# A change to a kernel

A Trainium2 kernel in raw Bass. Each change is traced through the code before it is run; then its result is given, and at the end why.

## The inputs

From the reference program:

~~~python
kernel_name = 'mk_seq_preln_d2_jaxref_r8_1499e8'
~~~

The reference program's inputs, by name, type and shape:

~~~text
L0_attn_hidden_states: float32 [4, 1024, 128]
L0_attn_wq: float32 [128, 128]
L0_attn_bq: float32 [128]
L0_attn_wk: float32 [128, 128]
L0_attn_bk: float32 [128]
L0_attn_wv: float32 [128, 128]
L0_attn_bv: float32 [128]
L0_attn_wo: float32 [128, 128]
L0_attn_bo: float32 [128]
L0_attn_wfq: float32 [128, 128]
L0_attn_bfq: float32 [128]
L0_attn_wfg: float32 [128, 128]
L0_attn_bfg: float32 [128]
L0_attn_up: float32 [16, 1, 8]
L0_attn_uz: float32 [16, 1, 8]
L0_ffn_gate_w: float32 [64, 128]
L0_ffn_gate_b: float32 [64]
L0_ffn_w1: float32 [64, 88, 128]
L0_ffn_w2: float32 [64, 128, 88]
L0_ffn_w3: float32 [64, 88, 128]
L0_ffn_ws1: float32 [176, 128]
L0_ffn_ws2: float32 [128, 176]
L0_ffn_ws3: float32 [176, 128]
L1_attn_ln1_g: float32 [128]
L1_attn_ln1_b: float32 [128]
L1_attn_wq: float32 [128, 128]
L1_attn_wk: float32 [128, 128]
L1_attn_wv: float32 [128, 128]
L1_attn_wo: float32 [128, 128]
L1_attn_bo: float32 [128]
L1_attn_ln2_g: float32 [128]
L1_attn_ln2_b: float32 [128]
L1_attn_w_ff1: float32 [128, 512]
L1_attn_b_ff1: float32 [512]
L1_attn_w_ff2: float32 [512, 128]
L1_attn_b_ff2: float32 [128]
L1_attn_w_d: float32 [128, 128]
L1_attn_b_d: float32 [128]
L1_ffn_router_w: float32 [8, 128]
L1_ffn_gate_w: float32 [8, 128, 256]
L1_ffn_gate_b: float32 [8, 256]
L1_ffn_up_w: float32 [8, 128, 256]
L1_ffn_up_b: float32 [8, 256]
L1_ffn_down_w: float32 [8, 256, 128]
L1_ffn_down_b: float32 [8, 128]
~~~

## The kernel

This version passes the check below. Parts that the changes do not touch are left out, as marked.

~~~python
from contextlib import ExitStack
import concourse.bass as bass
from concourse import mybir
F32 = mybir.dt.float32
F32R = mybir.dt.float32r
BF16 = mybir.dt.bfloat16
I32 = mybir.dt.int32
U32 = mybir.dt.uint32
ALU = mybir.AluOpType
ACT = mybir.ActivationFunctionType
X_AXIS = mybir.AxisListType.X
P = 128
D = 128
B, S = 4, 1024
NT = B * S // P
TB = S // P
H0, DH0 = 16, 8
GH = 4
# ... lines 19 to 21 left out
START = 1
def stand_alone(eng):
    eng.nop(nofuse=True)
class Steps:
    def __init__(self, eng, sem, base=0, alone=False):
        self.eng, self.sem, self.base, self.alone, self.n = eng, sem, base, alone, 0
    def done(self, ins):
        ins.then_inc(self.sem, 1)
        self.n += 1
    def settle(self):
        self.eng.wait_ge(self.sem, self.base + self.n)
        if self.alone:
            stand_alone(self.eng)
    def do(self, ins):
        self.done(ins)
        self.settle()
def project_batches(nc, t, sem, ps):
    ctx = ExitStack()
    with ctx:
        def sb(name, shape, dt=F32):
            return ctx.enter_context(nc.sbuf_tensor(name, shape, dt))
# ... lines 43 to 49 left out
        mv = sb("mv", [P, TB, 2])
# ... lines 51 to 53 left out
        xT = sb("xT", [P, S])
# ... lines 55 to 60 left out
        g2 = sb("g2", [P, TB, H0])
        g3 = sb("g3", [P, TB, H0])
        X, qkv, gco = t["X"], t["qkv"], t["gco"]
        loaded, own, rst, trd, act, pe = (sem(n) for n in (
            "p1_loaded", "p1_dve_steps", "p1_rstd_ready", "p1_xn_ready", "p1_act_steps", "p1_pe_steps"))
        tok, evac = sem("p1_qkv_ready"), sem("p1_qkv_taken")
        halfs = sem("p1_half_ready")
        block = ctx.enter_context(nc.Block())
# ... lines 69 to 85 left out
        DVE_STEPS = TB + 11
        ACT_STEPS = 2 + 1 + 2 + 1
        PE_STEPS = 5
        @block.gpsimd
        def _(pool):
            pool.memset(half[:], -0.5).then_inc(halfs, 1)
            pool.wait_ge(halfs, 1)
            with pool.Fori(0, B) as b:
                pool.wait_ge(own, 3 + b * DVE_STEPS + TB + 2)
                pool.tensor_tensor(rstd[:], rstd[:], half[:], ALU.pow).then_inc(rst, 1)
# ... lines 96 to 186 left out
def attend(nc, t, sem, ps):
    ctx = ExitStack()
    with ctx:
        def sb(name, shape, dt=F32):
            return ctx.enter_context(nc.sbuf_tensor(name, shape, dt))
        STEPS = 16
# ... lines 193 to 203 left out
        mx, rowmax = sb("mx", [P, TB, GH, 2]), sb("rowmax", [P, TB, GH])
# ... lines 205 to 218 left out
        block = ctx.enter_context(nc.Block())
# ... lines 220 to 225 left out
        FIRST = sorted(halves(0, "Q", 0) + halves(0, "K", 0) + maxima(0.1, 0) + halves(5.2, "Q", 1)
                       + halves(7.4, "K", 1), key=lambda x: x[0])
# ... lines 228 to 240 left out
        NF, NE = len(FIRST), len(batch_events(False))
# ... lines 242 to 255 left out
        def _(sp):
            for counter in (tp_full, pv_done, tp_free, p_ready, half_copied, qk_copied):
                sp.sem_inc(counter, START)
            sp.dma_start(kconst[:], t["kconst"]).then_inc(ld, 16)
            sp.wait_ge(init, INIT)
            rows = t["ybuf"].rearrange("(p n) d -> p (n d)", p=P)
            n = rows.shape[1] // zeros.shape[1]
            for i in range(n):
                sp.dma_start(rows[:, bass.ts(i, zeros.shape[1])], zeros[:]).then_inc(zeroed, 16)
            sp.wait_ge(zeroed, 16 * n)
# ... lines 266 to 326 left out
        def _(e):
            def turned(b, kind, u, c):
                return START + (b * NG + u) * 4 + (2 if kind == "K" else 0) + c + 1
            def event(b, ev, n):
                _, kind, u, at = ev.events[n]
                bank = ev.bank(n)
# ... lines 333 to 351 left out
                else:
# ... lines 353 to 356 left out
                    src = {"Q": qrow, "K": krow, "M": mrow}[kind]
# ... lines 358 to 362 left out
            def score_step(b, n):
                g, hf, kt, pair = n // 32, n // 16 % 2, n // 2 % 8, n % 2
# ... lines 365 to 372 left out
            def values_step(b, k):
                g, hf, kt = k // STEPS, k // 8 % 2, k % 8
# ... lines 375 to 402 left out
            first = Events(FIRST)
# ... lines 404 to 409 left out
        def _(a):
            def operands(b, ev, n):
                _, kind, u, c = ev.events[n]
                bank, half = ev.bank(n), slice(c * 512, (c + 1) * 512)
# ... lines 414 to 438 left out
            first = Events(FIRST)
# ... lines 440 to 449 left out
        def _(dve):
# ... lines 451 to 455 left out
            def event(b, ev, n):
                _, kind, u, at = ev.events[n]
                bank = ev.bank(n)
# ... lines 459 to 470 left out
                if kind == "C":
                    v = bank[:].rearrange("p (i h r) -> p i h r", i=4, h=GH)
                    dve.reciprocal(rden[:, u % 2], v[:, :, :, DH0]).then_inc(dve_c, 1)
# ... lines 474 to 477 left out
                    dve.tensor_tensor(o, v[:, :, :, 0:DH0],
                                      rden[:, u % 2].unsqueeze(3).broadcast_to([P, 4, GH, DH0]),
                                      ALU.mult).then_inc(tp_free, 1)
                elif kind == "X":
                    h, i, c = at
                    dve.reduce_max(mx[:, i, h, c:c + 1], bank[:], X_AXIS).then_inc(tp_free, 1)
                else:
                    q = qT[u % NG][:, at * 512:(at + 1) * 512]
                    dve.tensor_tensor(q, f32(q), bank[:], ALU.add).then_inc(tp_free, 1)
# ... lines 487 to 490 left out
            first = Events(FIRST)
            for n in range(NF):
                event(0, first, n)
            with dve.Fori(0, B - 1) as b:
                batch(b, False)
            batch(B - 1, True)
CH = 4
NC = NT // CH
E0, K0, CAP, I0 = 64, 6, 64, 88
SI = 2 * I0
ROW = 2 * D
N_TOK = B * S
def chunks(eng, body):
    body(0, 0, True, False)
    with eng.Fori(0, NC // 2 - 1) as c2:
# ... lines 506 to 511 stand in the diff
    s.do(dve.tensor_tensor(tmp[:, 1, :], stats[:, :, 2], stats[:, :, 5], ALU.add))
    s.done(dve.tensor_scalar(mv[:, 0, :], mv[:, 0, :], 0.5, None, ALU.mult))
    s.done(dve.tensor_scalar(tmp[:, 1, :], tmp[:, 1, :], 1.0 / D, EPS, ALU.mult, ALU.add))
    s.do(dve.scalar_tensor_tensor(out=tmp[:, 0, :], in0=tmp[:, 0, :], scalar=0.25, in1=tmp[:, 0, :],
                                  op0=ALU.mult, op1=ALU.mult))
    s.do(dve.tensor_tensor(mv[:, 1, :], tmp[:, 0, :], tmp[:, 1, :], ALU.add))
STATS_STEPS = 7
def output_projection(nc, t, sem, ps):
    ctx = ExitStack()
    with ctx:
        def sb(name, shape, dt=F32):
            return ctx.enter_context(nc.sbuf_tensor(name, shape, dt))
# ... lines 524 to 527 left out
        X, att, mv = t["X"], t["att"], t["mv"]
        loaded, biased, taken, turned, turned_sb, proj, added, own, varr = (sem("p3_" + n) for n in (
            "loaded", "x_biased", "ctx_taken", "turned", "turned_copied", "projected", "added",
            "dve_steps", "var_ready"))
        block = ctx.enter_context(nc.Block())
        @block.sync
        def _(sp):
            for counter in (turned, added):
                sp.sem_inc(counter, START)
            sp.dma_start(wo[:], t["wo"]).then_inc(loaded, 16)
            sp.dma_start(bo[:], t["bo"].partition_broadcast(P)).then_inc(loaded, 16)
        @block.gpsimd
        def _(pool):
            pool.wait_ge(loaded, 32)
            with pool.Fori(0, NC) as c:
                pool.tensor_tensor(X[:, bass.ds(c * CH, CH), :], X[:, bass.ds(c * CH, CH), :],
                                   bo[:].unsqueeze(1).broadcast_to([P, CH, D]), ALU.add).then_inc(biased, 1)
            pool.wait_ge(own, STATS_STEPS)
            pool.tensor_tensor(mv[:, 1, :], mv[:, 1, :], t["neg_half"][:, 0:NT], ALU.pow).then_inc(varr, 1)
            pool.wait_ge(varr, 1)
        @block.scalar
        def _(a):
            with a.Fori(0, NC // 2) as c2:
                for i in range(2):
                    c = 2 * c2 + i
                    a.wait_ge(turned, START + c)
                    a.activation(ctile[:, i, :, :], att[:, bass.ds(c * CH, CH), :], ACT.Copy).then_inc(taken, 1)
                    a.wait_ge(turned, START + c + 1)
                    a.activation(cT[:, i, :], ps[i][:], ACT.Copy).then_inc(turned_sb, 1)
        @block.tensor
        def _(e):
            e.wait_ge(loaded, 32)
            with e.Fori(0, NC // 2) as c2:
                for i in range(2):
# ... lines 562 to 564 left out
                        last = e.transpose(ps[i][:, k * P:(k + 1) * P], ctile[:, i, k, :], t["ident"][:])
                    last.then_inc(turned, 1)
                    e.wait_ge(turned_sb, c + 1)
# ... lines 568 to 573 left out
        def _(dve):
            with dve.Fori(0, NC // 2) as c2:
                for i in range(2):
# ... lines 577 to 579 left out
                    xc = X[:, bass.ds(c * CH, CH), :]
                    dve.tensor_tensor(xc, xc, ps[2 + i][:].rearrange("p (k d) -> p k d", k=CH),
                                      ALU.add).then_inc(added, 1)
                    dve.wait_ge(added, START + c + 1)
                    for k in range(CH):
                        dve.bn_stats(stats[:, c * CH + k, :], X[:, c * CH + k, :]).then_inc(t["stat_sem"], 1)
            dve.wait_ge(t["stat_sem"], NT)
            finish_stats(dve, Steps(dve, own), stats, mv, tmp, NT)
def gate_and_shared(nc, t, sem, ps):
    ctx = ExitStack()
    with ctx:
        def sb(name, shape, dt=F32):
            return ctx.enter_context(nc.sbuf_tensor(name, shape, dt))
        gw, gb = sb("gw", [P, E0]), sb("gb", [P, E0])
        ws1, ws3 = sb("ws1", [P, SI]), sb("ws3", [P, SI])
        ws2 = sb("ws2", [I0, 2, D])
        tokv = sb("tokv", [P, NT])
        xrow = sb("xrow", [P, 2, CH, ROW])
        xnT = sb("xnT", [P, 2, CH * P])
        mx, den = sb("gmx", [P, 2, CH]), sb("gden", [P, 2, CH])
        sc = sb("gsc", [P, CH, E0])
        sel, rep, mask = sb("sel", [P, CH, E0]), sb("rep", [P, CH, E0]), sb("mask", [P, CH, E0])
        top = sb("top", [P, CH, 8])
        keyrow = sb("keyrow", [P, CH, E0])
        zero = sb("gzero", [P, E0])
        silu = sb("silu", [I0, 2 * CH * P])
        hid = sb("hid", [I0, 2, 2 * CH * P])
        X, mv, keys = t["X"], t["mv"], t["keys"]
        (loaded, norm, turned, turned_sb, up, sil, hrd, down, gat, ex, own, kt, stored, ysum) = (
            sem("p4_" + n) for n in ("loaded", "x_normed", "turned", "turned_copied", "up_done", "silu_done",
                                     "hidden_ready", "down_done", "gate_done", "exp_done", "dve_steps",
                                     "keys_turned", "rows_stored", "z_added"))
        block = ctx.enter_context(nc.Block())
        rows = t["rows"].rearrange("(c k p) r -> c p k r", k=CH, p=P)
        DVE_STEPS = 9 + 3 * CH
# ... lines 615 to 621 stand in the diff
                sp.dma_start(dst, t[src]).then_inc(loaded, 16)
            sp.dma_start(gb[:], t["gate_b0"].partition_broadcast(P)).then_inc(loaded, 16)
            with sp.Fori(0, NC // 2) as c2:
                for i in range(2):
                    c = 2 * c2 + i
                    sp.wait_ge(own, FIRST + (c + 1) * DVE_STEPS)
                    sp.dma_start(rows[c], xrow[:, i, :, :]).then_inc(stored, 16)
# ... lines 629 to 731 stand in the diff
        def sb(name, shape, dt=F32):
            return ctx.enter_context(nc.sbuf_tensor(name, shape, dt))
        half = N_TOK // 2
        fold = sb("fold", [P, half])
        work = sb("work", [P, half])
        first = sb("firstk", [P, CAP])
        both = sb("bothk", [E0, 2 * CAP])
        both2 = sb("bothk2", [E0, 2 * CAP])
        found = sb("found", [E0, CAP])
        keys, slotv = t["keys"], t["slotv"]
        own, turned = sem("p5_dve_steps"), sem("p5_turned")
        block = ctx.enter_context(nc.Block())
        @block.vector
        def _(dve):
            s = Steps(dve, own)
            s.done(dve.tensor_copy(fold[0:E0, :], keys[:, 0:half]))
            s.do(dve.tensor_copy(fold[E0:P, :], keys[:, half:N_TOK]))
            def largest(out, a, b):
                for r in range(CAP // 8):
                    s.do(dve.max(out[:, r * 8:(r + 1) * 8], a[:]))
                    s.do(dve.match_replace(b[:], out[:, r * 8:(r + 1) * 8], a[:], 0.0))
                    a, b = b, a
            largest(first, fold, work)
# ... lines 755 to 757 left out
            dve.wait_ge(turned, 1)
# ... lines 759 to 761 left out
            s.do(dve.tensor_scalar(t["tok"][:], slotv[:], -1.0, float(N_TOK), ALU.mult, ALU.add))
            s.do(dve.tensor_scalar(t["gidx"][:], t["tok"][:], float(N_TOK - 1), None, ALU.min))
            s.do(dve.tensor_scalar(t["full"][:], slotv[:], 0.0, None, ALU.is_gt))
            t["pick_steps"] = s.n
        @block.tensor
        def _(e):
            e.wait_ge(own, t["pick_steps"] - 5)
            e.transpose(ps[0][0:CAP, 0:E0], found[:], t["ident"][0:E0, 0:E0]).then_inc(turned, 1)
def routed_experts(nc, t, sem, ps):
    ctx = ExitStack()
    with ctx:
        def sb(name, shape, dt=F32):
            return ctx.enter_context(nc.sbuf_tensor(name, shape, dt))
        GT = 4
        NGR = E0 // 2 // GT
        EG = 2 * GT
        w1 = sb("w1b", [P, 2, EG * I0])
        w3 = sb("w3b", [P, 2, EG * I0])
        w2 = sb("w2b", [I0, 2, EG * D])
        xg = [sb(f"xg{i}", [P, GT, ROW]) for i in range(2)]
        sidx = [sb(f"sidx{i}", [P, GT], I32) for i in range(2)]
        didx = [sb(f"didx{i}", [P, GT], I32) for i in range(2)]
# ... lines 784 to 812 stand in the diff
                    pool.indirect_dma_start(
# ... lines 814 to 899 stand in the diff
KSCALE = DH1 ** -0.25
# ... lines 901 to 912 stand in the diff
    for n in ("gate7", "up7"):
        w[n + "_high"], w[n + "_low"] = sb(n + "h", [P, E1, F1], F32R), sb(n + "l", [P, E1, F1], F32R)
    w["down7"] = sb("down7", [P, E1, NF, D])
    w["loaded"], w["split_high"], w["split"] = (sem("w7_" + n) for n in ("loaded", "high_parts", "low_parts"))
    def load(sp):
        for dst, n in (("gate7", "gate_w1"), ("up7", "up_w1")):
            sp.dma_start(w[dst][:], t[n].rearrange("e d f -> d e f")).then_inc(w["loaded"], 16)
        sp.dma_start(w["down7"][:].rearrange("p e n d -> p (e n) d"),
                     t["down_w1"].rearrange("e (n p) d -> p (e n) d", p=P)).then_inc(w["loaded"], 16)
    def split(pool):
        pool.wait_ge(w["loaded"], 48)
# ... lines 924 to 926 left out
        for n in ("gate7", "up7"):
            pool.tensor_tensor(w[n + "_low"][:], w[n][:], w[n + "_high"][:].bitcast(F32), ALU.subtract)\
# ... lines 929 to 932 left out
def combine(nc, t, sem, ps):
    ctx = ExitStack()
    with ctx:
        def sb(name, shape, dt=F32):
            return ctx.enter_context(nc.sbuf_tensor(name, shape, dt))
        YB = 4
        yk = sb("yk", [P, YB, CH, K0 * D])
        ysum = sb("ysumt", [P, CH, D])
        stats, tmp = sb("stats7", [P, NT, 6]), sb("tmp7", [P, 2, NT])
        X, XO, mv = t["X"], t["XO"], t["mv"]
        ld = [sem(f"p7_rows_loaded_{i}") for i in range(YB)]
        summed, added, stat, own, var1, nrm = (sem("p7_" + n) for n in (
            "summed", "added", "stats", "dve_steps", "rstd_ready", "normed"))
        block = ctx.enter_context(nc.Block())
        y = t["ybuf"].rearrange("(c k p s) d -> c p k (s d)", k=CH, p=P, s=K0)
        @block.sync
        def _(sp):
            sp.sem_inc(summed, START)
# ... lines 951 to 961 left out
        def _(pool):
            rstd_of(pool, t, own, STATS_STEPS, var1)
            rstd_of(pool, t, own, 2 * STATS_STEPS, var1)
            pool.wait_ge(var1, 2)
        @block.vector
        def _(dve):
            with dve.Fori(0, NC // YB) as c4:
                for i in range(YB):
# ... lines 970 to 976 left out
                    xc = X[:, bass.ds(c * CH, CH), :]
                    dve.tensor_tensor(xc, xc, ysum[:], ALU.add).then_inc(added, 1)
                    dve.wait_ge(added, c + 1)
                    for k in range(CH):
                        dve.bn_stats(stats[:, c * CH + k, :], X[:, c * CH + k, :]).then_inc(stat, 1)
# ... lines 982 to 984 left out
            with dve.Fori(0, NC) as c:
                normalise_chunk(dve, XO[:, bass.ds(c * CH, CH), :], X, mv, c).then_inc(nrm, 1)
# ... lines 987 to 991 left out
def linear_attention(nc, t, sem, ps):
    ctx = ExitStack()
    with ctx:
        def sb(name, shape, dt=F32):
            return ctx.enter_context(nc.sbuf_tensor(name, shape, dt))
        CB = TB // CH
# ... lines 998 to 1011 left out
        XO, mv = t["XO"], t["mv"]
        ld, own, nrm, act, pe, biased, stat, rst, own2 = (sem("p8_" + n) for n in (
            "loaded", "dve_steps", "normed", "act_steps", "pe_steps", "xo_biased", "stats", "rstd_ready",
            "stat_steps"))
        block = ctx.enter_context(nc.Block())
        DVE_STEPS, ACT_STEPS, PE_STEPS = 6 * CB + 5 + 2, 4 * CB + 1 + 2, 4 * CB + 4
        @block.sync
        def _(sp):
            for dst, n in ((wk[:], "l1_wk"), (wqv[:, 0:D], "l1_wq"), (wqv[:, D:2 * D], "l1_wv"),
                           (wo[:], "l1_wo"), (block32[:], "block32")):
                sp.dma_start(dst, t[n]).then_inc(ld, 16)
            sp.dma_start(bo[:], t["l1_bo"].partition_broadcast(P)).then_inc(ld, 16)
            for i, n in enumerate(("ln1_g", "ln1_b")):
                sp.dma_start(lncol[:, i:i + 1], t[n].rearrange("(p a) -> p a", a=1)).then_inc(ld, 16)
        LOADED = 16 * 8
        @block.gpsimd
        def _(pool):
            t["w7"]["do_split"](pool)
            pool.wait_ge(ld, LOADED)
            with pool.Fori(0, B) as b:
                pool.wait_ge(nrm, (b + 1) * CB)
                xc = XO[:, bass.ds(b * TB, TB), :]
                pool.tensor_tensor(xc, xc, bo[:].unsqueeze(1).broadcast_to([P, TB, D]), ALU.add)\
                    .then_inc(biased, 1)
            rstd_of(pool, t, own2, STATS_STEPS, rst)
            pool.wait_ge(rst, 1)
# ... lines 1038 to 1106 left out
        def _(dve):
            dve.wait_ge(ld, LOADED)
            with dve.Fori(0, B) as b:
# ... lines 1110 to 1147 left out
                for c in range(CB):
                    xc = XO[:, bass.ds(b * TB + c * CH, CH), :]
# ... lines 1150 to 1157 left out
def feed_forward(nc, t, sem, ps):
    ctx = ExitStack()
    with ctx:
        def sb(name, shape, dt=F32):
            return ctx.enter_context(nc.sbuf_tensor(name, shape, dt))
        NF = FF // P
        wf1, wf2, wd = sb("wf1", [P, FF]), sb("wf2", [P, NF, D]), sb("wd", [P, D])
# ... lines 1165 to 1171 left out
        X, XO, mv = t["X"], t["XO"], t["mv"]
        ld, nrm, turned, hts, f1, gl, f2, ysum, yturned, yts, d1, xs, stat, own, rst, yb_r, xb_r = (
            sem("p9_" + n) for n in (
                "loaded", "normed", "turned", "turned_copied", "ff1_done", "gelu_done", "ff2_done",
                "y_summed", "y_turned", "y_copied", "wd_done", "x_added", "stats", "dve_steps",
                "rstd_ready", "y_biased", "x_biased"))
        block = ctx.enter_context(nc.Block())
# ... lines 1179 to 1208 left out
            def turn(c, i):
                e.wait_ge(nrm, c + 1)
                for k in range(CH):
                    last = e.transpose(ps[0][:, k * P:(k + 1) * P], h[:, i, k, :], t["ident"][:])
                last.then_inc(turned, 1)
# ... lines 1214 to 1253 left out
            def turned_rows(c, i):
                a.wait_ge(turned, START + c + 1)
                a.activation(hT[:, i, :], ps[0][:], ACT.Identity, bias=lncol[:, 1:2],
                             scale=lncol[:, 0:1]).then_inc(hts, 1)
# ... lines 1258 to 1277 left out
            def normalise(c, i):
                dve.wait_ge(turned, START + c - 1)
                normalise_chunk(dve, h[:, i, :, :], XO, mv, c).then_inc(nrm, 1)
# ... lines 1281 to 1294 left out
            def body(c, i, first, last):
                if not last:
                    normalise(c + 1, 1 - i)
                if not first:
                    back(c - 1, 1 - i)
                if last:
                    back(c, i)
# ... lines 1302 to 1305 left out
def experts_of_two(nc, t, sem, ps):
    ctx = ExitStack()
    with ctx:
        def sb(name, shape, dt=F32):
            return ctx.enter_context(nc.sbuf_tensor(name, shape, dt))
        NF = F1 // P
        w = t["w7"]
        wdn = w["down7"]
        gate, upw = ([w[n + "_high"], w[n + "_low"]] for n in ("gate7", "up7"))
# ... lines 1315 to 1317 left out
        xf, xT = sb("xf7", [P, CH, D]), sb("xf7T", [P, CH * P])
        xh, xl = sb("xf7h", [P, 2, CH * P], F32R), sb("xf7l", [P, 2, CH * P], F32R)
        sc, rep, top = sb("sc7", [P, CH, E1]), sb("rep7", [P, CH, E1]), sb("top7", [P, CH, 8])
        prob, mx, pw = sb("prob7", [P, CH, E1]), sb("mx7", [P, CH]), sb("pw7", [P, 2, CH, E1])
        pT = sb("pT7", [E1, CH * P])
        sil = sb("sil7", [P, 2, CH * P])
        hid = sb("hid7", [P, 2, NF, CH * P])
        acc = sb("acc7", [P, 2, CH, D])
        X, mv = t["X"], t["mv"]
        ld, nrm, turned, xts, xls, own, ex, rt, pt, ptr, db, ini, gu, sl, hd, dn, ac, st = (
            sem("p10_" + n) for n in (
                "loaded", "normed", "turned", "turned_copied", "low_ready", "dve_steps", "exp_done", "routed",
                "p_turned", "p_copied", "bias_done", "acc_begun", "gate_up_done", "silu_done",
                "hidden_ready", "down_done", "accumulated", "stored"))
        block = ctx.enter_context(nc.Block())
        DVE_STEPS = 12 + 2 * CH
# ... lines 1334 to 1354 left out
            def turn(c, i):
                e.wait_ge(nrm, c + 1)
                e.wait_ge(ini, START + c)
                for k in range(CH):
                    last = e.transpose(ps[0][:, k * P:(k + 1) * P], xf[:, k, :], t["ident"][:])
                last.then_inc(turned, 1)
# ... lines 1361 to 1421 left out
            def turned_rows(c, i):
                a.wait_ge(turned, START + c + 1)
                a.wait_ge(rt, START + c)
                a.activation(xT[:], ps[0][:], ACT.Copy).then_inc(xts, 1)
                a.activation(xh[:, i, :], ps[0][:], ACT.Copy).then_inc(xts, 1)
            def exponentials(c):
                a.wait_ge(own, c * DVE_STEPS + 2)
                a.activation(prob[:], sc[:], ACT.Exp).then_inc(ex, 1)
# ... lines 1430 to 1446 left out
            def bc(ap):
                return ap.unsqueeze(2).broadcast_to([P, CH, E1])
# ... lines 1449 to 1526 left out
        def sb(name, shape, dt=F32, c=ctx):
            return c.enter_context(nc.sbuf_tensor(name, shape, dt))
        def sem(name):
            return ctx.enter_context(nc.semaphore(name))
        psum = ctx.enter_context(nc.psum_tensor("psum", [P, 4096], F32))
        ps = [psum[:, i * 512:(i + 1) * 512] for i in range(8)]
# ... lines 1533 to 1535 left out
        ident = sb("ident", [P, P])
        t["X"] = sb("X", [P, NT, D])
        t["mv"] = sb("mv_all", [P, 2, NT])
# ... lines 1539 to 1543 left out
            def _(sp):
                sp.dma_start(ident[:], t["ident"]).then_inc(consts, 16)
                sp.wait_ge(consts, 16)
            @block.gpsimd
            def _(pool):
                pool.memset(t["neg_half"][:], -0.5)
# ... lines 1550 to 1562 left out
                t["keys"] = sb("keys", [E0, N_TOK], F32, c2)
# ... lines 1564 to 1585 left out
def kernel(**inputs):
# ... lines 1587 to 1616 left out
    t["rows"] = nc.dram_tensor("token_rows", (N_TOK, ROW), F32, kind="Internal").ap()
    t["ybuf"] = nc.dram_tensor("pick_rows", (N_TOK * K0, D), F32, kind="Internal").ap()
# ... lines 1619 to 1621 left out
~~~

## The check

Each version is built for the chip and then run in the instruction-level simulator with its race detector on. The run must end, and the outputs must be finite and agree with the reference within bounds. A version can fail by a data race, a semaphore race, a deadlock, NaN or inf, wrong values, a read of memory that it has not written, or a refusal by the build. The simulator fills memory that was never written with NaN and refuses most reads of bytes that still belong to an earlier tile.

## Change 1, to the kernel above

~~~diff
--- before.py
+++ after.py
@@ -506,6 +506,12 @@
         for i in range(2):
             body(2 * c2 + 1 + i, (1 + i) % 2, False, False)
     body(NC - 1, 1, False, True)
+def normalise_chunk(dve, out, src, mv, c):
+    for k in range(CH):
+        tile = c * CH + k
+        last = dve.tensor_scalar(out[:, k, :], src[:, tile, :], mv[:, 0, bass.ds(tile, 1)],
+                                 mv[:, 1, bass.ds(tile, 1)], ALU.subtract, ALU.mult)
+    return last
 def finish_stats(dve, s, stats, mv, tmp, n):
     s.done(dve.tensor_tensor(mv[:, 0, :], stats[:, :, 1], stats[:, :, 4], ALU.add))
     s.done(dve.tensor_tensor(tmp[:, 0, :], stats[:, :, 1], stats[:, :, 4], ALU.subtract))
@@ -615,7 +621,7 @@
         FIRST = 2
         @block.sync
         def _(sp):
-            for counter in (stored, hrd, ysum, kt):
+            for counter in (stored, hrd, ysum, kt, t["keys_in"]):
                 sp.sem_inc(counter, START)
             for dst, src in ((gw[:], "gate_wT"), (ws1[:], "ws1T"), (ws3[:], "ws3T"), (ws2[:], "ws2T"),
                              (tokv[:], "tokv")):
@@ -629,103 +635,145 @@
             sp.wait_ge(stored, START + 16 * NC)
         @block.scalar
         def _(a):
-            with a.Fori(0, NC // 2) as c2:
-                for i in range(2):
-                    c = 2 * c2 + i
-                    a.wait_ge(turned, c + 1)
-                    a.activation(xnT[:, i, :], ps[0][:], ACT.Copy).then_inc(turned_sb, 1)
-                    a.wait_ge(own, FIRST + c * DVE_STEPS + 2)
-                    a.activation(xrow[:, i, :, D:D + E0], sc[:], ACT.Exp).then_inc(ex, 1)
-                    a.wait_ge(up, c + 1)
-                    a.wait_ge(hrd, START + c)
-                    a.activation(silu[:], t["bank23"][0:I0, :], ACT.Silu).then_inc(sil, 1)
+            def exponentials(c, i):
+                a.wait_ge(own, FIRST + c * DVE_STEPS + 2)
+                a.activation(xrow[:, i, :, D:D + E0], sc[:], ACT.Exp).then_inc(ex, 1)
+            def body(c, i, first, last):
+                a.wait_ge(up, c + 1)
+                a.wait_ge(hrd, START + c)
+                a.activation(silu[:], t["bank23"][0:I0, :], ACT.Silu).then_inc(sil, 1)
+                if not last:
+                    exponentials(c + 1, 1 - i)
+            exponentials(0, 0)
+            chunks(a, body)
         @block.tensor
         def _(e):
             e.wait_ge(loaded, 16 * 6)
-            with e.Fori(0, NC // 2) as c2:
-                for i in range(2):
-                    c = 2 * c2 + i
-                    e.wait_ge(norm, c + 1)
-                    for k in range(CH):
-                        last = e.transpose(ps[0][:, k * P:(k + 1) * P], xrow[:, i, k, 0:D], t["ident"][:])
-                    last.then_inc(turned, 1)
-                    e.wait_ge(turned_sb, c + 1)
-                    for k in range(CH):
-                        last = e.matmul(ps[1][:, k * E0:(k + 1) * E0], xnT[:, i, k * P:(k + 1) * P], gw[:],
+            def turn(c, i):
+                e.wait_ge(norm, c + 1)
+                for k in range(CH):
+                    last = e.transpose(ps[0][:, k * P:(k + 1) * P], xrow[:, i, k, 0:D], t["ident"][:])
+                last.then_inc(turned, 1)
+            def gate(c, i, first=False):
+                e.wait_ge(turned_sb, c + 1)
+                if not first:
+                    e.wait_ge(own, FIRST + (c - 1) * DVE_STEPS + 2)
+                    stand_alone(e)
+                for k in range(CH):
+                    last = e.matmul(ps[1][:, k * E0:(k + 1) * E0], xnT[:, i, k * P:(k + 1) * P], gw[:],
+                                    start=True, stop=True)
+                last.then_inc(gat, 1)
+            def turn_keys(c):
+                e.wait_ge(own, FIRST + (c + 1) * DVE_STEPS)
+                e.wait_ge(t["keys_in"], START + c)
+                stand_alone(e)
+                for k in range(CH):
+                    last = e.transpose(ps[7][0:E0, k * P:(k + 1) * P], keyrow[:, k, :], t["ident"][:])
+                last.then_inc(kt, 1)
+            def down_rows(c, i):
+                e.wait_ge(hrd, START + c + 1)
+                e.wait_ge(ysum, START + c)
+                for k in range(CH):
+                    for f in range(2):
+                        last = e.matmul(ps[6][:, k * D:(k + 1) * D],
+                                        hid[:, i, f * CH * P + k * P:f * CH * P + (k + 1) * P],
+                                        ws2[:, f, :], start=(f == 0), stop=(f == 1))
+                last.then_inc(down, 1)
+            def body(c, i, first, last_chunk):
+                e.wait_ge(turned_sb, c + 1)
+                e.wait_ge(hrd, START + c)
+                for w, bank in ((ws1, 2), (ws3, 4)):
+                    for f in range(2):
+                        last = e.matmul(ps[bank + f][0:I0, :], w[:, f * I0:(f + 1) * I0], xnT[:, i, :],
                                         start=True, stop=True)
-                    last.then_inc(gat, 1)
-                    e.wait_ge(hrd, START + c)
-                    for w, bank in ((ws1, 2), (ws3, 4)):
-                        for f in range(2):
-                            last = e.matmul(ps[bank + f][0:I0, :], w[:, f * I0:(f + 1) * I0], xnT[:, i, :],
-                                            start=True, stop=True)
-                    last.then_inc(up, 1)
-                    e.wait_ge(hrd, START + c + 1)
-                    e.wait_ge(ysum, START + c)
-                    for k in range(CH):
-                        for f in range(2):
-                            last = e.matmul(ps[6][:, k * D:(k + 1) * D],
-                                            hid[:, i, f * CH * P + k * P:f * CH * P + (k + 1) * P],
-                                            ws2[:, f, :], start=(f == 0), stop=(f == 1))
-                    last.then_inc(down, 1)
-                    e.wait_ge(own, FIRST + (c + 1) * DVE_STEPS)
-                    stand_alone(e)
-                    for k in range(CH):
-                        last = e.transpose(ps[7][0:E0, k * P:(k + 1) * P], keyrow[:, k, :], t["ident"][:])
-                    last.then_inc(kt, 1)
+                last.then_inc(up, 1)
+                if not last_chunk:
+                    turn(c + 1, 1 - i)
+                if not first:
+                    turn_keys(c - 1)
+                    down_rows(c - 1, 1 - i)
+                if not last_chunk:
+                    gate(c + 1, 1 - i)
+                else:
+                    turn_keys(c)
+                    down_rows(c, i)
+            turn(0, 0)
+            gate(0, 0, first=True)
+            chunks(e, body)
         @block.vector
         def _(dve):
             dve.wait_ge(loaded, 16 * 6)
             s = Steps(dve, own)
             s.done(dve.memset(zero[:], 0.0))
             s.do(dve.memset(xrow[:], 0.0))
+            def bc(ap):
+                return ap.unsqueeze(2).broadcast_to([P, CH, E0])
             def normalise(c, i):
-                for k in range(CH):
-                    tile = c * CH + k
-                    last = dve.tensor_scalar(xrow[:, i, k, 0:D], X[:, tile, :], mv[:, 0, bass.ds(tile, 1)],
-                                             mv[:, 1, bass.ds(tile, 1)], ALU.subtract, ALU.mult)
-                last.then_inc(norm, 1)
-            with dve.Fori(0, NC // 2) as c2:
-                for i in range(2):
-                    c = 2 * c2 + i
-                    s = Steps(dve, own, FIRST + c * DVE_STEPS, alone=True)
-                    dve.wait_ge(stored, START + 16 * c)
-                    normalise(c, i)
-                    dve.wait_ge(gat, c + 1)
-                    g = ps[1][:, 0:CH * E0].rearrange("p (k e) -> p k e", k=CH)
-                    bc = lambda ap: ap.unsqueeze(2).broadcast_to([P, CH, E0])
-                    score, rank = xrow[:, i, :, D:D + E0], xrow[:, i, :, D + E0:ROW]
-                    s.do(dve.reduce_max(mx[:, i, :], g, X_AXIS))
-                    s.do(dve.tensor_tensor(sc[:], g, bc(mx[:, i, :]), ALU.subtract))
-                    dve.wait_ge(sil, c + 1)
-                    dve.tensor_tensor(hid[:, i, :], silu[:], t["bank45"][0:I0, :], ALU.mult).then_inc(hrd, 1)
-                    dve.wait_ge(ex, c + 1)
-                    s.do(dve.reduce_sum(den[:, i, :], score, X_AXIS))
-                    s.do(dve.reciprocal(den[:, i, :], den[:, i, :]))
-                    s.do(dve.tensor_tensor(score, score, bc(den[:, i, :]), ALU.mult))
-                    s.do(dve.tensor_tensor(sel[:], score, gb[:].unsqueeze(1).broadcast_to([P, CH, E0]),
-                                           ALU.add))
-                    for k in range(CH):
-                        s.done(dve.max(top[:, k, :], sel[:, k, :]))
-                    s.settle()
-                    s.do(dve.memset(top[:, :, K0:8], 3.0e38))
-                    for k in range(CH):
-                        s.done(dve.match_replace(rep[:, k, :], top[:, k, :], sel[:, k, :], -3.0e38))
-                    s.settle()
-                    s.do(dve.tensor_tensor(mask[:], rep[:], sel[:], ALU.not_equal))
-                    for k in range(CH):
-                        s.done(dve.tensor_tensor_scan(xrow[:, i, k, D + E0:ROW], mask[:, k, :], zero[:],
-                                                      0.0, ALU.add, ALU.add))
+                normalise_chunk(dve, xrow[:, i, :, 0:D], X, mv, c).then_inc(norm, 1)
+            def turned_rows(c, i):
+                dve.wait_ge(turned, c + 1)
+                dve.tensor_copy(xnT[:, i, :], ps[0][:]).then_inc(turned_sb, 1)
+            def logits(c, i):
+                s = Steps(dve, own, FIRST + c * DVE_STEPS, alone=True)
+                dve.wait_ge(gat, c + 1)
+                g = ps[1][:, 0:CH * E0].rearrange("p (k e) -> p k e", k=CH)
+                s.do(dve.reduce_max(mx[:, i, :], g, X_AXIS))
+                s.do(dve.tensor_tensor(sc[:], g, bc(mx[:, i, :]), ALU.subtract))
+            def picks(c, i, first):
+                s = Steps(dve, own, FIRST + c * DVE_STEPS + 2, alone=True)
+                score = xrow[:, i, :, D:D + E0]
+                dve.wait_ge(ex, c + 1)
+                s.do(dve.reduce_sum(den[:, i, :], score, X_AXIS))
+                s.do(dve.reciprocal(den[:, i, :], den[:, i, :]))
+                s.do(dve.tensor_tensor(score, score, bc(den[:, i, :]), ALU.mult))
+                s.do(dve.tensor_tensor(sel[:], score, gb[:].unsqueeze(1).broadcast_to([P, CH, E0]),
+                                       ALU.add))
+                for k in range(CH):
+                    s.done(dve.max(top[:, k, :], sel[:, k, :]))
+                s.settle()
+                s.do(dve.memset(top[:, :, K0:8], 3.0e38))
+                for k in range(CH):
+                    s.done(dve.match_replace(rep[:, k, :], top[:, k, :], sel[:, k, :], -3.0e38))
+                s.settle()
+                s.do(dve.tensor_tensor(mask[:], rep[:], sel[:], ALU.not_equal))
+                for k in range(CH):
+                    s.done(dve.tensor_tensor_scan(xrow[:, i, k, D + E0:ROW], mask[:, k, :], zero[:],
+                                                  0.0, ALU.add, ALU.add))
+                if not first:
                     dve.wait_ge(kt, START + c)
-                    s.do(dve.tensor_tensor(keyrow[:], mask[:], bc(tokv[:, bass.ds(c * CH, CH)]), ALU.mult))
-                    assert s.n == DVE_STEPS
-                    dve.wait_ge(down, c + 1)
-                    xc = X[:, bass.ds(c * CH, CH), :]
-                    dve.tensor_tensor(xc, xc, ps[6][:].rearrange("p (k d) -> p k d", k=CH),
-                                      ALU.add).then_inc(ysum, 1)
-                    dve.wait_ge(kt, START + c + 1)
-                    dve.tensor_copy(keys[:, bass.ds(c * CH * P, CH * P)], ps[7][0:E0, :]).then_inc(t["keys_in"], 1)
-            dve.wait_ge(t["keys_in"], NC)
+                s.do(dve.tensor_tensor(keyrow[:], mask[:], bc(tokv[:, bass.ds(c * CH, CH)]), ALU.mult))
+                assert s.n == DVE_STEPS - 2
+            def hidden(c, i):
+                dve.wait_ge(sil, c + 1)
+                dve.tensor_tensor(hid[:, i, :], silu[:], t["bank45"][0:I0, :], ALU.mult).then_inc(hrd, 1)
+            def finish(c):
+                dve.wait_ge(kt, START + c + 1)
+                dve.tensor_copy(keys[:, bass.ds(c * CH * P, CH * P)], ps[7][0:E0, :])\
+                    .then_inc(t["keys_in"], 1)
+                dve.wait_ge(down, c + 1)
+                xc = X[:, bass.ds(c * CH, CH), :]
+                dve.tensor_tensor(xc, xc, ps[6][:].rearrange("p (k d) -> p k d", k=CH),
+                                  ALU.add).then_inc(ysum, 1)
+            def body(c, i, first, last):
+                if not last:
+                    if not first:
+                        dve.wait_ge(stored, START + 16 * c)
+                    normalise(c + 1, 1 - i)
+                picks(c, i, first)
+                if not last:
+                    turned_rows(c + 1, 1 - i)
+                hidden(c, i)
+                if not last:
+                    logits(c + 1, 1 - i)
+                if not first:
+                    finish(c - 1)
+                if last:
+                    finish(c)
+            normalise(0, 0)
+            turned_rows(0, 0)
+            logits(0, 0)
+            chunks(dve, body)
+            dve.wait_ge(t["keys_in"], START + NC)
 def pick_slots(nc, t, sem, ps):
     ctx = ExitStack()
     with ctx:
@@ -784,29 +832,62 @@
         yo = [sb(f"yo{i}", [P, GT, D]) for i in range(2)]
         xT = sb("xgT", [P, GT * P])
         silu = sb("silu5", [I0, GT * P])
-        hid = sb("hid5", [I0, GT * P])
-        sr = sb("scorerank", [P, GT, 2])
-        dst = sb("dstf", [P, GT])
-        wl, ixr, gth, turned, turned_sb, up, sil, hrd, down, own, sct, yrd = (sem("p6_" + n) for n in (
-            "weights", "index_ready", "gathered", "turned", "turned_copied", "up_done", "silu_done",
-            "hidden_ready", "down_done", "dve_steps", "scattered", "y_ready"))
+        hid = sb("hid5", [I0, 2, GT * P])
+        sr = sb("scorerank", [P, 2, GT, 2])
+        dst = sb("dstf", [P, NGR * GT])
+        (w13, wd, ixr, dxr, gth, turned, turned_sb, up, sil, hrd, down, own, sct, freed, yrd) = (
+            sem("p6_" + n) for n in (
+                "up_weights", "down_weights", "index_ready", "target_ready", "gathered", "turned", "turned_copied", "up_done",
+                "silu_done", "hidden_ready", "down_done", "dve_steps", "scattered", "scatter_over",
+                "y_ready"))
         block = ctx.enter_context(nc.Block())
         DVE_STEPS = EG + 4
         tok, full, gidx = t["tok"], t["full"], t["gidx"]
+        def groups(eng, body):
+            for g in range(2):
+                body(g, g, g, False)
+            with eng.Fori(1, NGR // 2 - 1) as g2:
+                for i in range(2):
+                    body(2 * g2 + i, i, 2, False)
+            body(NGR - 2, 0, 2, False)
+            body(NGR - 1, 1, 2, True)
         @block.sync
         def _(sp):
-            for counter in (down, yrd, hrd):
+            for counter in (up, down, yrd, hrd, freed):
                 sp.sem_inc(counter, START)
             with sp.Fori(0, NGR // 2) as g2:
                 for i in range(2):
                     g = 2 * g2 + i
+                    sp.wait_ge(up, START + g)
+                    sp.dma_start(w1[:, i, :], t["w1T"][:, bass.ds(g * EG * I0, EG * I0)]).then_inc(w13, 16)
+                    sp.dma_start(w3[:, i, :], t["w3T"][:, bass.ds(g * EG * I0, EG * I0)]).then_inc(w13, 16)
                     sp.wait_ge(down, START + g)
-                    sp.dma_start(w1[:, i, :], t["w1T"][:, bass.ds(g * EG * I0, EG * I0)]).then_inc(wl, 16)
-                    sp.dma_start(w3[:, i, :], t["w3T"][:, bass.ds(g * EG * I0, EG * I0)]).then_inc(wl, 16)
-                    sp.dma_start(w2[:, i, :], t["w2T"][:, bass.ds(g * EG * D, EG * D)]).then_inc(wl, 16)
+                    sp.dma_start(w2[:, i, :], t["w2T"][:, bass.ds(g * EG * D, EG * D)]).then_inc(wd, 16)
         @block.gpsimd
         def _(pool):
-            def scatter(g, i):
+            def gather(g, i, before):
+                if before:
+                    pool.wait_ge(gth, g * 16 * GT)
+                if before >= 2:
+                    pool.wait_ge(turned, g - 1)
+                    pool.wait_ge(own, (g - 1) * DVE_STEPS)
+                stand_alone(pool)
+                pool.tensor_copy(sidx[i][:], gidx[:, bass.ds(g * GT, GT)]).then_inc(ixr, 1)
+                pool.wait_ge(ixr, g + 1)
+                stand_alone(pool)
+                for k in range(GT):
+                    pool.indirect_dma_start(
+                        out=xg[i][:, k, :], out_offset=None, in_=t["rows"],
+                        in_offset=bass.IndirectOffsetOnAxis(ap=sidx[i][:, k:k + 1], axis=0)
+                    ).then_inc(gth, 16)
+            def scatter(g, i, before):
+                if before:
+                    pool.wait_ge(sct, g * 16 * GT)
+                pool.sem_inc(freed, 1)
+                pool.wait_ge(own, (g + 1) * DVE_STEPS)
+                stand_alone(pool)
+                pool.tensor_copy(didx[i][:], dst[:, bass.ds(g * GT, GT)]).then_inc(dxr, 1)
+                pool.wait_ge(dxr, g + 1)
                 pool.wait_ge(yrd, START + g + 1)
                 stand_alone(pool)
                 for k in range(GT):
@@ -814,86 +895,100 @@
                         out=t["ybuf"], out_offset=bass.IndirectOffsetOnAxis(ap=didx[i][:, k:k + 1], axis=0),
                         in_=yo[i][:, k, :], in_offset=None, bounds_check=N_TOK * K0 - 1,
                         oob_is_err=False).then_inc(sct, 16)
-            with pool.Fori(0, NGR // 2) as g2:
-                for i in range(2):
-                    g = 2 * g2 + i
-                    pool.wait_ge(yrd, START + g)
-                    stand_alone(pool)
-                    pool.tensor_copy(sidx[i][:], gidx[:, bass.ds(g * GT, GT)]).then_inc(ixr, 1)
-                    pool.wait_ge(ixr, g + 1)
-                    stand_alone(pool)
-                    for k in range(GT):
-                        pool.indirect_dma_start(
-                            out=xg[i][:, k, :], out_offset=None, in_=t["rows"],
-                            in_offset=bass.IndirectOffsetOnAxis(ap=sidx[i][:, k:k + 1], axis=0)
-                        ).then_inc(gth, 16)
-                    scatter(g, i)
-                pool.wait_ge(sct, 16 * GT * 2 * (g2 + 1))
-                stand_alone(pool)
+            def body(g, i, before, last):
+                if not last:
+                    gather(g + 1, 1 - i, before + 1)
+                if before:
+                    scatter(g - 1, 1 - i, before - 1)
+                if last:
+                    scatter(g, i, before)
+            gather(0, 0, 0)
+            groups(pool, body)
             pool.wait_ge(sct, 16 * GT * NGR)
         @block.scalar
         def _(a):
-            with a.Fori(0, NGR // 2) as g2:
-                for i in range(2):
-                    g = 2 * g2 + i
-                    a.wait_ge(turned, g + 1)
-                    a.activation(xT[:], ps[0][:], ACT.Copy).then_inc(turned_sb, 1)
-                    a.wait_ge(up, g + 1)
-                    a.activation(silu[:], ps[1][0:I0, :], ACT.Silu).then_inc(sil, 1)
+            with a.Fori(0, NGR) as g:
+                a.wait_ge(up, START + g + 1)
+                a.activation(silu[:], ps[1][0:I0, :], ACT.Silu).then_inc(sil, 1)
         @block.tensor
         def _(e):
-            with e.Fori(0, NGR // 2) as g2:
-                for i in range(2):
-                    g = 2 * g2 + i
-                    e.wait_ge(gth, (g + 1) * 16 * GT)
-                    for k in range(GT):
-                        last = e.transpose(ps[0][:, k * P:(k + 1) * P], xg[i][:, k, 0:D], t["ident"][:])
-                    last.then_inc(turned, 1)
-                    e.wait_ge(turned_sb, g + 1)
-                    e.wait_ge(wl, (g + 1) * 48)
-                    e.wait_ge(hrd, START + g)
-                    for w, bank in ((w1, 1), (w3, 2)):
-                        for x in range(EG):
-                            last = e.matmul(ps[bank][0:I0, x * CAP:(x + 1) * CAP],
-                                            w[:, i, x * I0:(x + 1) * I0], xT[:, x * CAP:(x + 1) * CAP],
-                                            start=True, stop=True)
-                    last.then_inc(up, 1)
-                    e.wait_ge(hrd, START + g + 1)
-                    e.wait_ge(yrd, START + g)
+            def turn(g, i):
+                e.wait_ge(gth, (g + 1) * 16 * GT)
+                for k in range(GT):
+                    last = e.transpose(ps[0][:, k * P:(k + 1) * P], xg[i][:, k, 0:D], t["ident"][:])
+                last.then_inc(turned, 1)
+            def down_rows(g, i):
+                e.wait_ge(wd, (g + 1) * 16)
+                e.wait_ge(hrd, START + g + 1)
+                e.wait_ge(yrd, START + g)
+                for x in range(EG):
+                    last = e.matmul(ps[3][(x % 2) * CAP:(x % 2 + 1) * CAP, (x // 2) * D:(x // 2 + 1) * D],
+                                    hid[:, i, x * CAP:(x + 1) * CAP], w2[:, i, x * D:(x + 1) * D],
+                                    start=True, stop=True)
+                last.then_inc(down, 1)
+            def body(g, i, before, last_group):
+                e.wait_ge(turned_sb, g + 1)
+                e.wait_ge(w13, (g + 1) * 32)
+                e.wait_ge(hrd, START + g)
+                for w, bank in ((w1, 1), (w3, 2)):
                     for x in range(EG):
-                        last = e.matmul(ps[3][(x % 2) * CAP:(x % 2 + 1) * CAP, (x // 2) * D:(x // 2 + 1) * D],
-                                        hid[:, x * CAP:(x + 1) * CAP], w2[:, i, x * D:(x + 1) * D],
+                        last = e.matmul(ps[bank][0:I0, x * CAP:(x + 1) * CAP],
+                                        w[:, i, x * I0:(x + 1) * I0], xT[:, x * CAP:(x + 1) * CAP],
                                         start=True, stop=True)
-                    last.then_inc(down, 1)
+                last.then_inc(up, 1)
+                if before:
+                    down_rows(g - 1, 1 - i)
+                if last_group:
+                    down_rows(g, i)
+                else:
+                    turn(g + 1, 1 - i)
+            turn(0, 0)
+            groups(e, body)
         @block.vector
         def _(dve):
-            with dve.Fori(0, NGR // 2) as g2:
-                for i in range(2):
-                    g = 2 * g2 + i
-                    s = Steps(dve, own, g * DVE_STEPS)
-                    dve.wait_ge(gth, (g + 1) * 16 * GT)
-                    dve.wait_ge(yrd, START + g)
-                    for k in range(GT):
-                        v = xg[i][:, k, D:ROW].rearrange("p (a e) -> p a e", a=2)
-                        for o in range(2):
-                            h = slice(o * CAP, (o + 1) * CAP)
-                            s.done(dve.tensor_copy(sr[h, k, :], v[h, :, bass.ds(g * EG + 2 * k + o, 1)]
-                                                   .squeeze(2)))
-                    s.settle()
-                    s.do(dve.tensor_tensor(sr[:, :, 0], sr[:, :, 0], full[:, bass.ds(g * GT, GT)], ALU.mult))
-                    s.do(dve.scalar_tensor_tensor(out=dst[:], in0=tok[:, bass.ds(g * GT, GT)],
-                                                  scalar=float(K0), in1=sr[:, :, 1], op0=ALU.mult,
-                                                  op1=ALU.add))
-                    s.do(dve.scalar_tensor_tensor(out=dst[:], in0=full[:, bass.ds(g * GT, GT)],
-                                                  scalar=-8.0, in1=dst[:], op0=ALU.mult, op1=ALU.add))
-                    s.do(dve.tensor_scalar(didx[i][:], dst[:], 7.0, None, ALU.add))
-                    assert s.n == DVE_STEPS
-                    dve.wait_ge(sil, g + 1)
-                    dve.tensor_tensor(hid[:], silu[:], ps[2][0:I0, :], ALU.mult).then_inc(hrd, 1)
-                    dve.wait_ge(down, START + g + 1)
-                    dve.tensor_tensor(yo[i][:], ps[3][:].rearrange("p (k d) -> p k d", k=GT),
-                                      sr[:, :, 0].unsqueeze(2).broadcast_to([P, GT, D]),
-                                      ALU.mult).then_inc(yrd, 1)
+            def addresses(g, i, before):
+                s = Steps(dve, own, g * DVE_STEPS)
+                dve.wait_ge(gth, (g + 1) * 16 * GT)
+                if before >= 2:
+                    dve.wait_ge(yrd, START + g - 1)
+                for k in range(GT):
+                    v = xg[i][:, k, D:ROW].rearrange("p (a e) -> p a e", a=2)
+                    for o in range(2):
+                        h = slice(o * CAP, (o + 1) * CAP)
+                        s.done(dve.tensor_copy(sr[h, i, k, :], v[h, :, bass.ds(g * EG + 2 * k + o, 1)]
+                                               .squeeze(2)))
+                s.settle()
+                s.do(dve.tensor_tensor(sr[:, i, :, 0], sr[:, i, :, 0], full[:, bass.ds(g * GT, GT)], ALU.mult))
+                d = dst[:, bass.ds(g * GT, GT)]
+                s.do(dve.scalar_tensor_tensor(out=d, in0=tok[:, bass.ds(g * GT, GT)],
+                                              scalar=float(K0), in1=sr[:, i, :, 1], op0=ALU.mult,
+                                              op1=ALU.add))
+                s.do(dve.scalar_tensor_tensor(out=d, in0=full[:, bass.ds(g * GT, GT)],
+                                              scalar=-8.0, in1=d, op0=ALU.mult, op1=ALU.add))
+                s.do(dve.tensor_scalar(d, d, 7.0, None, ALU.add))
+                assert s.n == DVE_STEPS
+            def turned_rows(g):
+                dve.wait_ge(turned, g + 1)
+                dve.tensor_copy(xT[:], ps[0][:]).then_inc(turned_sb, 1)
+            def results(g, i):
+                dve.wait_ge(freed, START + g)
+                dve.wait_ge(down, START + g + 1)
+                dve.tensor_tensor(yo[i][:], ps[3][:].rearrange("p (k d) -> p k d", k=GT),
+                                  sr[:, i, :, 0].unsqueeze(2).broadcast_to([P, GT, D]),
+                                  ALU.mult).then_inc(yrd, 1)
+            def body(g, i, before, last):
+                dve.wait_ge(sil, g + 1)
+                dve.tensor_tensor(hid[:, i, :], silu[:], ps[2][0:I0, :], ALU.mult).then_inc(hrd, 1)
+                if before:
+                    results(g - 1, 1 - i)
+                if last:
+                    results(g, i)
+                else:
+                    addresses(g + 1, 1 - i, before + 1)
+                    turned_rows(g + 1)
+            addresses(0, 0, 0)
+            turned_rows(0)
+            groups(dve, body)
 H1, DH1 = 4, 32
 FF = 4 * D
 E1, F1 = 8, 256
@@ -901,12 +996,6 @@
 def rstd_of(pool, t, own, steps, ready):
     pool.wait_ge(own, steps)
     pool.tensor_tensor(t["mv"][:, 1, :], t["mv"][:, 1, :], t["neg_half"][:, 0:NT], ALU.pow).then_inc(ready, 1)
-def normalise_chunk(dve, out, src, mv, c):
-    for k in range(CH):
-        tile = c * CH + k
-        last = dve.tensor_scalar(out[:, k, :], src[:, tile, :], mv[:, 0, bass.ds(tile, 1)],
-                                 mv[:, 1, bass.ds(tile, 1)], ALU.subtract, ALU.mult)
-    return last
 def expert_weights(nc, t, sb, sem):
     NF = F1 // P
     w = {n: sb(n, [P, E1, F1]) for n in ("gate7", "up7")}
~~~

### Trace

1. Hunks in order.
   - `normalise_chunk` moves up.
   - `gate_and_shared` sync adds `t["keys_in"]` to the START counters.
   - Scalar loses the `xnT` copy, and its Exp runs a chunk ahead.
   - Tensor becomes `turn`, `gate`, `turn_keys`, `down_rows` (ps[0], ps[1], ps[7], ps[6]) plus banks 2-5.
   - Vector becomes `normalise`, `turned_rows`, `logits`, `picks`, `hidden`, `finish`.
   - `routed_experts`: `hid` and `sr` get two slots, and `dst` gets NGR*GT columns. `wl` splits into `w13`/`wd`, `dxr` and `freed` are new, and `up` starts at START.
   - Gathers and scatters are pipelined, and the `xT` copy moves to vector.
   - The old `normalise_chunk` is deleted.

2. Trips. NC = 8: `chunks` gives c = 0, then 1..6, then 7, with i = c % 2. NGR = 8: `groups` gives 0, 1, Fori(1,3) giving 2..5, then 6, 7. Each index occurs once.

3. Does `own` in the gate match DVE_STEPS = 9 + 12 = 21? `logits` has 2. `picks` has 4 + 4 + 1 + 4 + 1 + 4 + 1 = 19, the asserted DVE_STEPS - 2. The base FIRST = 2 comes from the two memsets. Values after `logits(c)` are 2+21c+2 and after `picks(c)` 2+21(c+1), so the count closes.

4. xrow slots. `normalise(c+1, 1-i)` overwrites the slot stored for c-1. The wait `stored >= START + 16*c` needs stores 0..c-1. At c = 1 that is 17, so store 0 has landed. Store c cannot have been issued yet, since it follows `picks(c)`. At c = 0 slot 1 was only memset, and that was settled. Exp into slot 1-i waits for `logits(c+1)`, which follows the same stored wait.

5. Is `xnT[:, 1-i]` still being read when `turned_rows(c+1)` writes it? Its last readers are gate(c-1) and the up matmuls of c-1. `hidden(c-1)` waited `sil >= c`, and scalar before that waited `up >= c`. The chain orders them. ps[0] is rewritten by `turn(c+1)` only after `e.wait_ge(turned_sb, c + 1)`.

6. ps[1]: gate(c+1) waits `own >= FIRST + c*DVE_STEPS + 2`, so both `logits(c)` reads are over. Banks 2-5: body(c+1) waits `hrd >= START+c+1`. `hidden(c)` has read banks 4 and 5 by then, and it waited for Silu, which read 2 and 3. `silu` is protected by `hrd >= START + c`. `sc` is rewritten after `ex >= c+1`.

7. ps[7] and keyrow. `turn_keys(c-1)` waits `keys_in >= START+c-1`, so `finish(c-2)` has copied. `picks(c)` waits `kt >= START+c` before keyrow; the first chunk has no reader. ps[6] waits on `ysum`. `hid[:, i]` is rewritten two chunks later, after `finish(c-2)` waited `down >= c-1`.

8. Cycle in the gate? DVE body(1): normalise(2), then picks(1) needs kt >= 2. PE body(1) needs turned_sb >= 2 and hrd >= 2, both from DVE body(0). It then does turn(2) with norm >= 3, already given, then turn_keys(0). The kt wait is met, and then turned_rows(2), hidden(1) and logits(2) follow. down_rows(0) precedes gate(2) on PE and needs hrd >= 2 and ysum >= 1. At the end, PE does keys 6, down 6, keys 7, down 7. DVE does finish(6), finish(7), so there is no cycle.

9. START counters in the gate: can an engine's own increment stand in for the sync one? `turn_keys(0)` waits keys_in >= 1 before any DVE keys_in increment can arise. kt's first wait is 2, and key turn 1 needs `picks(1)`. Each wait therefore has one set of increments. The final wait of START + NC matches 1 + 8. Other uses of `keys_in` are in left-out lines.

10. Expert weights. Sync waits `up >= START+g` for w1/w3 and `down >= START+g` for w2. For g = 1: up(0) gives 2, so w13(1) loads. down(0) runs after up(1), so w2(1) loads afterwards. PE waits `w13 >= 32(g+1)` and `wd >= 16(g+1)`, and the next DMA on either counter cannot be in flight before those waits pass. The last trip, down(6) then w2(7) then down(7), has no circle.

11. Gather slots. gather(2) reuses slot 0 after gth >= 128, turned >= 1 and own >= 12, which covers DMA completion, the transpose and `addresses(0)`. Gather g waits `gth >= 64g`, so partial completion increments of two groups cannot fill one wait.

12. `addresses`: 8 + 4 = 12 = DVE_STEPS. `sr[:, i]` is reused at g >= 2 after `yrd >= START+g-1`, i.e. results(g-2). `dst` columns are per group. Pool copies them after own >= 12(g+1). `didx[i]` is reused after sct >= 64g. The F32 to I32 copy on pool is, like that into `sidx`, a `tensor_copy` between SBUF tiles.

13. xT is rewritten after `sil >= g+1`, hence after up(g). `hid[:, i]` is rewritten after results(g-2) waited for down. ps[3] waits `yrd >= START+g`. ps[1] and ps[2] wait on hrd.

14. Expert cycle? DVE body(2): results(1) needs freed >= 2, which pool gives at scatter(0) in its body(1), before waiting for yrd. addresses(3) needs gather(3), which follows scatter(0) needing results(0). That was done in body(1). The last, results(7), needs freed >= 8: scatter(6) gives it after sct >= 384. No cycle.

15. `yo[i]`: results(g) waits `freed >= START+g`, so the increment of scatter(g-1) has happened. That increment came after sct >= 64(g-1), so scatter(g-2) is over. Slot reuse is protected.

16. Can different increments meet `freed >= START` in results(0)? Sync adds 1. Pool adds 1 at scatter(0) after gth >= 128, turned >= 1 and own >= 12, none of which depends on sync, so the two are unordered. Yet results(0) sits after `sil >= 2`, which needs up(1), which needs weight DMAs issued after sync's increments. Sync's increment therefore always precedes the wait, and slot 0 needs no freeing. For results(1), freed >= 2 then truly needs pool's first. No data ordering is lost, though a strict detector could object to two unordered candidates at value 1.

17. Legality and space. The new DVE copies read one PSUM bank and write SBUF fp32. Pool touches only SBUF. Growth is about 2 KiB for `hid5` plus small tiles. `normalise_chunk` is still at module level for its other callers.

18. Weighing. No deadlock, lost slot protection or count error was found. The riskiest new access is the write of `yo[i]` against in-flight scatters, closed by `dve.wait_ge(freed, START + g)` after pool's `sct` wait. The remaining doubt is the unordered first increments of `freed`. The forecast is a pass, with a semaphore race as the likeliest failure.

Verdict before the run: it passes the check (chance of passing: 68 in 100).

### Result

The version passed the check.

## Why change 1 passed

A near version was refused by the build:

~~~text
ValueError: I-8153 (InstTensorCopy): ins[0], tensor 'psum', is in PSUM, which the Pool engine (nc.gpsimd) cannot read or write, and the compiler refuses it. Issue this instruction on nc.vector or nc.scalar, or give it a tensor in SBUF
  line 1652, in network: gate_and_shared(nc, t, sem, ps)
  line 636, in gate_and_shared: @block.gpsimd
  line 645, in _: turned_rows(0, 0)
  line 641, in turned_rows: pool.tensor_copy(xnT[:, i, :], ps[0][:]).then_inc(turned_sb, 1)
~~~

From that version to this one (the hunks that bear on the fault; 4 others are left out):

~~~diff
--- before.py
+++ after.py
@@ -634,15 +634,4 @@
                     sp.dma_start(rows[c], xrow[:, i, :, :]).then_inc(stored, 16)
             sp.wait_ge(stored, START + 16 * NC)
-        @block.gpsimd
-        def _(pool):
-            def turned_rows(c, i):
-                pool.wait_ge(turned, c + 1)
-                stand_alone(pool)
-                pool.tensor_copy(xnT[:, i, :], ps[0][:]).then_inc(turned_sb, 1)
-            def body(c, i, first, last):
-                if not last:
-                    turned_rows(c + 1, 1 - i)
-            turned_rows(0, 0)
-            chunks(pool, body)
         @block.scalar
         def _(a):
@@ -722,4 +711,7 @@
             def normalise(c, i):
                 normalise_chunk(dve, xrow[:, i, :, 0:D], X, mv, c).then_inc(norm, 1)
+            def turned_rows(c, i):
+                dve.wait_ge(turned, c + 1)
+                dve.tensor_copy(xnT[:, i, :], ps[0][:]).then_inc(turned_sb, 1)
             def logits(c, i):
                 s = Steps(dve, own, FIRST + c * DVE_STEPS, alone=True)
@@ -769,4 +761,6 @@
                     normalise(c + 1, 1 - i)
                 picks(c, i, first)
+                if not last:
+                    turned_rows(c + 1, 1 - i)
                 hidden(c, i)
                 if not last:
@@ -777,4 +771,5 @@
                     finish(c)
             normalise(0, 0)
+            turned_rows(0, 0)
             logits(0, 0)
             chunks(dve, body)
~~~

The easiest place to break was the new engine for the `xnT` copy. `turned_rows` reads `ps[0][:]`, a PSUM bank, and the near version issued it as `pool.tensor_copy(xnT[:, i, :], ps[0][:])`. The message refuses exactly that: `ins[0]`, tensor `psum`, "is in PSUM, which the Pool engine (nc.gpsimd) cannot read or write". The Trainium skill's PSUM page states the same rule: GpSimd has no PSUM access.

Here the line is `dve.tensor_copy(xnT[:, i, :], ps[0][:]).then_inc(turned_sb, 1)`, and VectorE may read PSUM.

Moving it into the vector stream also keeps the order. PE issues `turn(c + 1, 1 - i)` before `turn_keys(c - 1)`, and `turn` needs only `norm`, which `normalise(c + 1, 1 - i)` gives before `picks`. So `dve.wait_ge(turned, c + 1)` inside `turned_rows` closes no cycle. The bank is not rewritten early, because PE's body starts with `e.wait_ge(turned_sb, c + 1)` before the next `turn`.

The build stopped at the first refusal, so nothing of the near version was run, and its four other hunks, which are not printed here, were not tested.

On a chip. No chip run of this version is shown, and a pass in the simulator leaves that open.

The trace in hindsight. The forecast was right. Step 17 decided legality: the new DVE copies read one PSUM bank and the Pool copies stay in SBUF. Steps 5, 6 and 8 closed slot reuse and the cycle around the moved copy. The counts hold on recounting: 2 + 19 = 21, 8 + 4 = 12, and `freed` reaching 8 for `results(7)` after `sct` 384. The result settles step 16's doubt for the simulator: its detector raised nothing over the unordered first increments of `freed`. Step 9 left other uses of `keys_in` to left-out lines. Step 18 named `yo[i]` as riskiest, while the near version's refusal concerned the `xnT` copy, which step 17 had covered.

To carry over. When a copy out of PSUM moves to another engine, check first that the engine can reach PSUM (GpSimd cannot), then that its waits fit into that engine's in-order stream without a cycle.
